# A change to a kernel

A Trainium2 kernel in Tile. Each change is traced through the code before it is run; then its result is given, and at the end why.

## The inputs

From the reference program:

~~~python
kernel_name = 'mk_adj_preln_d2_adj_512_3f3451'
def setup_inputs(seed: int = 0):
    np.random.seed(seed)
    _w = jnp.asarray
    def _rec_inputs():
        import jax
        import jax.numpy as jnp
        _gk = jax.random.key(seed)
        x = -0.0002928 + 1 * jax.random.normal(jax.random.fold_in(_gk, 1), (32, 512, 512), jnp.float32)
        _a = jax.random.bernoulli(jax.random.fold_in(_gk, 2), 0.0078125, (512, 512))
        _af = _a.astype(jnp.float32)
        adj = _af
        return x, adj
    x, adj = _rec_inputs()
    def _L0_gnn_setup():
        import jax, jax.numpy as jnp
        import numpy as np
        B, N, D, H = (4, 2048, 512, 8)
        HD = D // H
        key = jax.random.key(seed)
        ks = jax.random.split(key, 10)
        x = jax.random.normal(ks[0], (B, N, D), dtype=jnp.float32)
        adj = (jax.random.uniform(ks[1], (N, N)) < 0.1).astype(jnp.float32)
        s = 1.0 / np.sqrt(D)
        Wq = jax.random.normal(ks[2], (D, D), dtype=jnp.float32) * s
        Wk = jax.random.normal(ks[3], (D, D), dtype=jnp.float32) * s
        Wv = jax.random.normal(ks[4], (D, D), dtype=jnp.float32) * s
        Wo = jax.random.normal(ks[5], (D, D), dtype=jnp.float32) * s
        bq = jnp.zeros((D,), jnp.float32)
        bk = jnp.zeros((D,), jnp.float32)
        bv = jnp.zeros((D,), jnp.float32)
        bo = jnp.zeros((D,), jnp.float32)
        return {'x': x, 'adj': adj, 'Wq': Wq, 'bq': bq, 'Wk': Wk, 'bk': bk, 'Wv': Wv, 'bv': bv, 'Wo': Wo, 'bo': bo}
    _L0_gnn_all = _L0_gnn_setup()
    _L0_gnn_in = {k: v for k, v in _L0_gnn_all.items() if k in ('Wq', 'bq', 'Wk', 'bk', 'Wv', 'bv', 'Wo', 'bo', )}
    del _L0_gnn_all
    def _L1_gnn_setup():
        import jax, jax.numpy as jnp
        import numpy as np
        ALPHA = 0.2
        key = jax.random.key(seed)
        k0, k1, k2, k3 = jax.random.split(key, 4)
        B, N, C, F = (64, 1024, 512, 512)
        x = jax.random.normal(k0, (B, N, C), dtype=jnp.float32)
        W = jax.random.normal(k1, (C, F), dtype=jnp.float32) * (1.414 / np.sqrt(C + F))
        a = jax.random.normal(k2, (2 * F, 1), dtype=jnp.float32) * (1.414 / np.sqrt(2 * F + 1))
        beta = jnp.ones((1,), dtype=jnp.float32)
        mask = (jax.random.uniform(k3, (N, N)) < 0.3).astype(jnp.float32)
        return {'x': x, 'W': W, 'a': a, 'beta': beta, 'mask': mask}
    _L1_gnn_all = _L1_gnn_setup()
    _L1_gnn_in = {k: v for k, v in _L1_gnn_all.items() if k in ('W', 'a', 'beta', )}
    del _L1_gnn_all
    return {
        "x": x,
        "adj": adj,
        "L0_gnn_Wq": _L0_gnn_in["Wq"],
        "L0_gnn_bq": _L0_gnn_in["bq"],
        "L0_gnn_Wk": _L0_gnn_in["Wk"],
        "L0_gnn_bk": _L0_gnn_in["bk"],
        "L0_gnn_Wv": _L0_gnn_in["Wv"],
        "L0_gnn_bv": _L0_gnn_in["bv"],
        "L0_gnn_Wo": _L0_gnn_in["Wo"],
        "L0_gnn_bo": _L0_gnn_in["bo"],
        "L1_gnn_W": _L1_gnn_in["W"],
        "L1_gnn_a": _L1_gnn_in["a"],
        "L1_gnn_beta": _L1_gnn_in["beta"],
    }
~~~

## The kernel

This version passes the check below.

~~~python
from contextlib import ExitStack
import concourse.bass as bass
import concourse.tile as tile
from concourse import mybir
from concourse.bass import ts
from concourse.masks import make_identity
from concourse._compat import with_exitstack
F32 = mybir.dt.float32
BF16 = mybir.dt.bfloat16
I32 = mybir.dt.int32
AF = mybir.ActivationFunctionType
ALU = mybir.AluOpType
AX = mybir.AxisListType
PE_ONLY = {mybir.EngineType.PE}
P = 128
HD = 64
NEG = -1e9
EPS = 1e-5
ALPHA = 0.2
BIG = 3.0e38
LIM0 = 30.0
LIM1 = 40.0
GROUP = 8
def bcast_rows(ap, n):
    return bass.AP(tensor=ap.tensor, offset=ap.offset, ap=[[0, P], [1, n]])
@with_exitstack
def kernel_body(
    ctx: ExitStack,
    tc: tile.TileContext,
    x: bass.AP,
    adj: bass.AP,
    Wq: bass.AP,
    bq: bass.AP,
    Wk: bass.AP,
    bk: bass.AP,
    Wv: bass.AP,
    bv: bass.AP,
    Wo: bass.AP,
    bo: bass.AP,
    W: bass.AP,
    a: bass.AP,
    beta: bass.AP,
    out: bass.AP,
):
    nc = tc.nc
    B, N, D = x.shape
    T = N // P
    C = D // P
    NP = D // P
    const = ctx.enter_context(tc.tile_pool(name="const", bufs=1))
    def ctile(shape, name, dt=F32):
        return const.tile(shape, dt, name=name, tag=name)
    def load_w(ap, name):
        w = ctile([P, C, D], name)
        nc.scalar.dma_start(w, ap.rearrange("(c p) f -> p c f", p=P))
        return w
    wq, wk, wv = load_w(Wq, "wq"), load_w(Wk, "wk"), load_w(Wv, "wv")
    wo, w1 = load_w(Wo, "wo"), load_w(W, "w1")
    bq_c, bk_c, bv_c = ctile([P, C], "bq_c"), ctile([P, C], "bk_c"), ctile([P, C], "bv_c")
    for dst, src in ((bq_c, bq), (bk_c, bk), (bv_c, bv)):
        nc.gpsimd.dma_start(
            dst, bass.AP(tensor=src.tensor, offset=src.offset, ap=[[1, P], [P, C]]),
            allow_slow_non_contiguous=True,
        )
    beta_b = ctile([P, 1], "beta_b")
    nc.gpsimd.dma_start(beta_b, bcast_rows(beta, 1))
    ident = ctile([P, P], "ident")
    make_identity(nc, ident)
    ones = ctile([P, P], "ones")
    nc.gpsimd.memset(ones, 1.0)
    mhalf = ctile([P, T], "mhalf")
    nc.gpsimd.memset(mhalf, -0.5)
    adjT = ctile([P, T, N], "adjT", BF16)
    nmT = ctile([P, T, N], "nmT", BF16)
    edge8 = ctile([P, N], "edge8")
    wa1_r, wa2_r = ctile([P, D], "wa1_r"), ctile([P, D], "wa2_r")
    c_row = ctile([P, D], "c_row")
    qm, km = ctile([P, C, N], "qm", BF16), ctile([P, C, N], "km", BF16)
    bmax = ctile([P, N], "bmax")
    smax = ctile([P, 2 * T], "smax")
    bad = ctile([P, T], "bad")
    kv = ctile([P, C, 32], "kv", BF16)
    flag = ctile([1, 1], "flag", I32)
    def row_bcast(psum, work, col, name):
        dg = work.tile([P, T, P], F32, name="dg" + name, tag="dg", bufs=1)
        nc.vector.tensor_tensor(
            dg, ident.unsqueeze(1).to_broadcast([P, T, P]),
            col.unsqueeze(2).to_broadcast([P, T, P]), op=ALU.mult,
        )
        p = psum.tile([P, N], F32, name="pb" + name, tag="mm")
        nc.tensor.matmul(p, ones, dg.rearrange("p t n -> p (t n)"), start=True, stop=True)
        return p
    with tc.tile_pool(name="setup", bufs=1) as work, tc.tile_pool(
        name="setup_psum", bufs=2, space=bass.MemoryType.PSUM
    ) as psum:
        adj_sb = work.tile([P, T, N], F32, name="adj_sb", tag="adj_sb")
        nc.sync.dma_start(adj_sb, adj.rearrange("(t p) k -> p t k", p=P))
        deg = work.tile([P, T], F32, name="deg", tag="deg")
        nc.vector.tensor_reduce(deg, adj_sb, axis=AX.X, op=ALU.max)
        e0 = work.tile([P, T], F32, name="e0", tag="e0")
        nc.vector.tensor_scalar(e0, deg, 0.0, 1.0, op0=ALU.is_equal, op1=ALU.mult)
        sq = work.tile([P, T, N], F32, name="sq", tag="sq")
        nc.vector.scalar_tensor_tensor(sq, adj_sb, -1.0, adj_sb, op0=ALU.add, op1=ALU.mult)
        nc.vector.tensor_reduce(bad, sq, axis=AX.X, op=ALU.max, apply_absolute_value=True)
        pe0 = row_bcast(psum, work, e0, "e0")
        e0_r = work.tile([P, N], F32, name="e0_r", tag="e0_r")
        nc.scalar.copy(e0_r, pe0)
        nc.vector.tensor_scalar(edge8, e0_r, -(HD ** -0.5), HD ** -0.5, op0=ALU.mult, op1=ALU.add)
        for k in range(T):
            p = psum.tile([P, N], F32, name=f"pa_{k}", tag="mm")
            for t in range(T):
                nc.tensor.transpose(p[:, ts(t, P)], adj_sb[:, t, ts(k, P)], ident)
            nc.scalar.copy(adjT[:, k, :], p)
            m = work.tile([P, N], F32, name=f"m_{k}", tag="m", bufs=2)
            nc.vector.tensor_tensor(m, p, e0_r, op=ALU.max)
            nc.vector.tensor_scalar(nmT[:, k, :], m, -NEG, NEG, op0=ALU.mult, op1=ALU.add)
        wa = work.tile([P, 2, C], F32, name="wa", tag="wa")
        for g in range(2):
            ar = work.tile([P, D], F32, name=f"a_{g}", tag="ar", bufs=2)
            nc.gpsimd.dma_start(ar, bass.AP(tensor=a.tensor, offset=a.offset + g * D, ap=[[0, P], [1, D]]))
            for c in range(C):
                scr = work.tile([P, D], F32, name=f"scr_{g}_{c}", tag="scr", bufs=2)
                nc.vector.tensor_tensor_reduce(
                    scr, w1[:, c, :], ar, 1.0, 0.0,
                    op0=ALU.mult, op1=ALU.add, accum_out=wa[:, g, c : c + 1],
                )
        for g, dst in ((0, wa1_r), (1, wa2_r)):
            p = row_bcast(psum, work, wa[:, g, :], f"wa{g}")
            nc.scalar.copy(dst, p)
        nc.gpsimd.dma_start(c_row, bcast_rows(bo, D))
        p = psum.tile([P, D], F32, name="pc", tag="mm")
        for c in range(C):
            r = work.tile([P, P], F32, name=f"bvr_{c}", tag="bvr", bufs=2)
            nc.vector.tensor_copy(r, bv_c[:, c : c + 1].to_broadcast([P, P]))
            nc.tensor.matmul(p, r, wo[:, c, :], start=c == 0, stop=c == C - 1)
        nc.vector.tensor_add(c_row, c_row, p)
        nc.vector.memset(bmax, 0.0)
        nc.vector.memset(smax, 0.0)
        nc.vector.memset(kv, 0.0)
    fast = ExitStack()
    work = fast.enter_context(tc.tile_pool(name="work", bufs=2))
    psum = fast.enter_context(tc.tile_pool(name="psum", bufs=2, space=bass.MemoryType.PSUM))
    def wtile(shape, name, tag, bufs, dt=F32):
        return work.tile(shape, dt, name=name, tag=tag, bufs=bufs)
    def stats(src, t, u, mv, rstd):
        st = wtile([P, 6], f"st_{u}_{t}", "st", 4)
        nc.vector.bn_stats(st, src)
        nc.vector.bn_aggr(mv, st)
        nc.vector.tensor_scalar_add(rstd, mv[:, 1:2], EPS)
        nc.gpsimd.tensor_tensor(rstd, rstd, mhalf[:, 0:1], op=ALU.pow)
    def load(b):
        xs = []
        for t in range(T):
            r = wtile([P, D], f"x_{b}_{t}", "x", 4)
            nc.sync.dma_start(r, x[b, ts(t, P), :])
            xs.append(r)
        return xs
    def norm0(b, xs):
        for t in range(T):
            mv = wtile([P, 2], f"mv0_{b}_{t}", "mv0", 4)
            rstd = wtile([P, 1], f"rs0_{b}_{t}", "rs0", 4)
            stats(xs[t], t, f"a{b}", mv, rstd)
            nc.vector.tensor_scalar(
                xs[t], xs[t], mv[:, 0:1], rstd, op0=ALU.subtract, op1=ALU.mult
            )
    def turn(b, xs, hT, c):
        p = psum.tile([P, N], F32, name=f"pn_{b}_{c}", tag="mm")
        for t in range(T):
            nc.tensor.transpose(p[:, ts(t, P)], xs[t][:, ts(c, P)], ident)
        h = wtile([P, N], f"hT_{b}_{c}", "T", 12)
        nc.scalar.activation(h, p, AF.Relu)
        hT.append(h)
    def proj_q(b, hT, f, qT):
        p = psum.tile([P, N], F32, name=f"pq_{b}_{f}", tag="mm")
        for c in range(C):
            nc.tensor.matmul(p, wq[:, c, ts(f, P)], hT[c], start=c == 0, stop=c == C - 1)
        qf = wtile([P, N], f"qf_{b}_{f}", "qf", 1)
        nc.scalar.activation(qf, p, AF.Identity, bias=bq_c[:, f : f + 1])
        q = wtile([P, N], f"qT_{b}_{f}", "qT", 6)
        nc.gpsimd.tensor_tensor(q, qf, edge8, op=ALU.mult)
        bound(b, f, qm[:, f, :], p, bq_c[:, f : f + 1])
        qT.append(q)
    def proj_k(b, hT, f, kT):
        p = psum.tile([P, N], F32, name=f"pk_{b}_{f}", tag="mm")
        for c in range(C):
            nc.tensor.matmul(p, wk[:, c, ts(f, P)], hT[c], start=c == 0, stop=c == C - 1)
        k = wtile([P, N], f"kT_{b}_{f}", "kT", 6)
        nc.scalar.activation(k, p, AF.Identity, bias=bk_c[:, f : f + 1])
        bound(b, f, km[:, f, :], p, bk_c[:, f : f + 1])
        kT.append(k)
    def bound(b, f, m, p, bias):
        if b % GROUP == 0:
            nc.scalar.activation(m, p, AF.Abs, bias=bias)
        else:
            r = wtile([P, N], f"ab_{b}_{f}", "ab", 1, BF16)
            nc.scalar.activation(r, p, AF.Abs, bias=bias)
            nc.vector.tensor_tensor(m, m, r, op=ALU.max)
    def bound_rows(b):
        kx = wtile([P, C], f"kx_{b}", "kx", 1)
        nc.vector.tensor_reduce(kx, km, axis=AX.X, op=ALU.max)
        nc.vector.tensor_copy(kv[:HD, :, 0:1], kx[:HD].unsqueeze(2))
        nc.vector.tensor_copy(kv[HD:, :, 1:2], kx[HD:].unsqueeze(2))
    def bound_group(b):
        p = psum.tile([P, N], F32, name=f"pbd_{b}", tag="mm")
        for f in range(C):
            nc.tensor.matmul(p[ts(f, 32), :], kv[:, f, :], qm[:, f, :], start=True, stop=True)
        nc.vector.tensor_tensor(bmax, bmax, p, op=ALU.max)
    def proj_v(b, hT, t, v):
        p = psum.tile([P, D], F32, name=f"pv_{b}_{t}", tag="mm")
        for c in range(C):
            nc.tensor.matmul(p, hT[c][:, ts(t, P)], wv[:, c, :], start=c == 0, stop=c == C - 1)
        s = wtile([P, D], f"v_{b}_{t}", "v", 8)
        nc.scalar.copy(s, p)
        v.append(s)
    def scores(b, j, k, st):
        p = psum.tile([P, 2, N], F32, name=f"ps_{b}_{j}_{k}", tag="s")
        for s in range(2):
            rows = slice(s * HD, (s + 1) * HD)
            nc.tensor.matmul(
                p[:, s, :], st["kT"][j][rows, ts(k, P)], st["qT"][j][rows, :], start=True, stop=True
            )
        e = wtile([P, 2, N], f"e_{b}_{j}_{k}", "e", 6)
        nc.vector.tensor_tensor(
            e, p, nmT[:, k, :].unsqueeze(1).to_broadcast([P, 2, N]), op=ALU.add
        )
        nc.scalar.activation(e, e, AF.Exp)
        st["e"][j].append(e)
        if k == 1:
            st["es"][j] = wtile([P, 2, N], f"es_{b}_{j}", "es", 1)
        if k:
            one, es = (st["e"][j][0] if k == 1 else st["es"][j]), st["es"][j]
            for s in range(2):
                nc.gpsimd.tensor_tensor(es[:, s, :], one[:, s, :], e[:, s, :], op=ALU.add)
    def attend(b, j, st):
        po = psum.tile([P, N], F32, name=f"po_{b}_{j}", tag="o")
        e, v = st["e"][j], st["v"]
        for k in range(T):
            for s in range(2):
                nc.tensor.matmul(
                    po[s * HD : (s + 1) * HD, :],
                    v[k][:, (2 * j + s) * HD : (2 * j + s + 1) * HD],
                    e[k][:, s, :], start=k == 0, stop=k == T - 1,
                )
        pd = psum.tile([P, N], F32, name=f"pd_{b}_{j}", tag="o")
        for s in range(2):
            nc.tensor.matmul(
                pd[s * HD : (s + 1) * HD, :], ones[:, :HD], st["es"][j][:, s, :], start=True, stop=True
            )
        o = wtile([P, N], f"oT_{b}_{j}", "T", 12)
        nc.scalar.copy(o, po)
        rd = wtile([P, N], f"rd_{b}_{j}", "rd", 1)
        nc.vector.reciprocal(rd, pd)
        nc.gpsimd.tensor_tensor(o, o, rd, op=ALU.mult)
        st["oT"].append(o)
    def residual(b, st):
        st["x1"] = []
        for t in range(T):
            r = wtile([P, D], f"x1_{b}_{t}", "x1", 5)
            nc.sync.dma_start(r, x[b, ts(t, P), :])
            nc.gpsimd.tensor_tensor(r, r, c_row, op=ALU.add)
            st["x1"].append(r)
    def out_proj(b, t, st):
        p = psum.tile([P, D], F32, name=f"pw_{b}_{t}", tag="mm")
        for c in range(C):
            nc.tensor.matmul(
                p, st["oT"][c][:, ts(t, P)], wo[:, c, :], start=c == 0, stop=c == C - 1
            )
        x1 = st["x1"][t]
        nc.vector.tensor_tensor(x1, p, x1, op=ALU.add)
        mv = wtile([P, 2], f"mv1_{b}_{t}", "mv1", 4)
        rstd = wtile([P, 1], f"rs1_{b}_{t}", "rs1", 4)
        stats(x1, t, f"b{b}", mv, rstd)
        nb = wtile([P, 1], f"nb_{b}_{t}", "nb", 4)
        nc.vector.scalar_tensor_tensor(nb, mv[:, 0:1], -1.0, rstd, op0=ALU.mult, op1=ALU.mult)
        hn = wtile([P, D], f"hn_{b}_{t}", "hn", 4)
        nc.scalar.activation(hn, x1, AF.Relu, bias=nb, scale=rstd)
        st["hn"].append(hn)
        if t == 0:
            st["s12"] = wtile([P, 2, T], f"s12_{b}", "s12", 2)
        for g, r in ((0, wa1_r), (1, wa2_r)):
            scr = wtile([P, D], f"scr_{b}_{t}_{g}", "y", 2)
            nc.vector.tensor_tensor_reduce(
                scr, hn, r, 1.0, 0.0, op0=ALU.mult, op1=ALU.add,
                accum_out=st["s12"][:, g, t : t + 1],
            )
    def logits(b, st):
        s12 = st["s12"]
        sa = wtile([P, 2 * T], f"sa_{b}", "sa", 2)
        nc.scalar.activation(sa, s12.rearrange("p g t -> p (g t)"), AF.Abs)
        nc.vector.tensor_tensor(smax, smax, sa, op=ALU.max)
        p = row_bcast(psum, work, s12[:, 0, :], f"s1_{b}")
        for k in range(T):
            z = wtile([P, N], f"at_{b}_{k}", "at", 4)
            nc.vector.scalar_tensor_tensor(
                z, p, s12[:, 1, k : k + 1], adjT[:, k, :], op0=ALU.add, op1=ALU.mult
            )
            nc.vector.scalar_tensor_tensor(z, z, ALPHA, z, op0=ALU.mult, op1=ALU.max)
            nc.scalar.activation(z, z, AF.Exp)
            st["at"].append(z)
            if k == 1:
                st["as"] = wtile([P, N], f"as_{b}", "as", 1)
                nc.gpsimd.tensor_tensor(st["as"], st["at"][0], z, op=ALU.add)
            elif k > 1:
                nc.gpsimd.tensor_tensor(st["as"], st["as"], z, op=ALU.add)
    def diagonal(b, st):
        pd = psum.tile([P, T, HD], F32, name=f"pe_{b}", tag="mm")
        for t in range(T):
            nc.tensor.matmul(pd[:, t, :], st["as"][:, ts(t, P)], ones[:, :HD], start=True, stop=True)
        bd = wtile([P, T], f"bd_{b}", "bd", 2)
        nc.vector.tensor_scalar(bd, pd[:, :, 0], beta_b, 1.0, op0=ALU.mult, op1=ALU.mult)
        rd = wtile([P, T], f"rd1_{b}", "rd1", 2)
        nc.vector.reciprocal(rd, pd[:, :, 0])
        st["rd1"] = rd
        for k in range(T):
            d = st["at"][k][:, ts(k, P)]
            nc.vector.scalar_tensor_tensor(d, ident, bd[:, k : k + 1], d, op0=ALU.mult, op1=ALU.add)
    def gather(b, c, st):
        p = psum.tile([P, N], F32, name=f"pg_{b}_{c}", tag="mm")
        for k in range(T):
            nc.tensor.matmul(
                p, st["hn"][k][:, ts(c, P)], st["at"][k], start=k == 0, stop=k == T - 1
            )
        g = wtile([P, N], f"gT_{b}_{c}", "T", 12)
        nc.scalar.copy(g, p)
        st["gT"].append(g)
    def final(b, t, st):
        p = psum.tile([P, D], F32, name=f"py_{b}_{t}", tag="mm")
        for c in range(C):
            nc.tensor.matmul(
                p, st["gT"][c][:, ts(t, P)], w1[:, c, :], start=c == 0, stop=c == C - 1
            )
        r = st["rd1"][:, t : t + 1]
        y = wtile([P, D], f"y_{b}_{t}", "y", 2)
        nc.scalar.activation(y, p, AF.Exp, scale=r)
        nc.vector.tensor_scalar(y, y, 1.0, -1.0, op0=ALU.min, op1=ALU.add)
        nc.vector.scalar_tensor_tensor(y, p, r, y, op0=ALU.mult, op1=ALU.max)
        nc.gpsimd.tensor_tensor(y, y, st["x1"][t], op=ALU.add)
        nc.sync.dma_start(out[b, ts(t, P), :], y)
    states = {}
    def new_state(b):
        states[b] = {
            "x": load(b), "hT": [], "qT": [], "kT": [], "v": [], "e": [[] for _ in range(NP)], "es": {},
            "oT": [], "hn": [], "at": [], "gT": [],
        }
    def front_groups(b):
        s = states[b]
        for f in range(C):
            yield lambda f=f: proj_q(b, s["hT"], f, s["qT"])
            yield lambda f=f: proj_k(b, s["hT"], f, s["kT"])
        for t in range(T):
            yield lambda t=t: proj_v(b, s["hT"], t, s["v"])
    def dense(b):
        def of(n, make, count=4):
            if n is None:
                return [None] * count
            return [lambda i=i: make(n, i) for i in range(count)]
        nxt = b + 1 if b + 1 < B else None
        prev = b - 1 if 0 <= b - 1 < B else None
        old = b - 2 if b >= 2 else None
        s, so = states.get(prev), states.get(old)
        G = of(old, lambda n, c: gather(n, c, so))
        Y = of(old, lambda n, t: final(n, t, so))
        W = of(prev, lambda n, t: out_proj(n, t, s))
        F = list(front_groups(nxt)) if nxt is not None else [None] * 12
        V = F[8:]
        L = [(lambda: (new_state(b + 2), norm0(b + 2, states[b + 2]["x"]))) if b + 2 < B else None]
        lg = of(prev, lambda n, i: logits(n, s), 1)
        D = of(prev, lambda n, i: diagonal(n, s), 1)
        whole = nxt is not None and (nxt % GROUP == GROUP - 1 or nxt == B - 1)
        K = [(lambda: bound_rows(nxt)) if whole else None]
        Q = [(lambda: bound_group(nxt)) if whole else None]
        order = (
            G + [Y[0], F[0], Y[1], F[1], W[0], Y[2], W[1], F[2], W[2], Y[3], W[3], F[3], F[4]]
            + L + [F[5]] + lg + [F[6], F[7]] + K + [V[0], V[1]] + D + Q + [V[2], V[3]]
        )
        return [g for g in order if g is not None]
    def attention(b):
        s, units = states.get(b), []
        for j in range(NP):
            if s is not None:
                units.append(lambda j=j: (scores(b, j, 0, s), scores(b, j, 1, s)))
            if j or b - 1 in states:
                units.append(
                    (lambda j=j: attend(b, j - 1, s)) if j
                    else (lambda: attend(b - 1, NP - 1, states[b - 1]))
                )
            if s is None:
                break
            units.append(lambda j=j: (scores(b, j, 2, s), scores(b, j, 3, s)))
        return units
    with tc.manual_schedule(engines=PE_ONLY):
        new_state(0)
        norm0(0, states[0]["x"])
        for c in range(C):
            turn(0, states[0]["x"], states[0]["hT"], c)
        if B > 1:
            new_state(1)
            norm0(1, states[1]["x"])
        for g in front_groups(0):
            g()
        for b in range(B + 2):
            if b + 1 < B:
                for c in range(C):
                    turn(b + 1, states[b + 1]["x"], states[b + 1]["hT"], c)
            units, groups = attention(b), dense(b)
            if 1 <= b <= B:
                residual(b - 1, states[b - 1])
            n, done = max(len(units), 1), 0
            for i in range(n):
                if units:
                    units[i]()
                upto = len(groups) * (i + 1) // n
                for g in groups[done:upto]:
                    g()
                done = upto
            states.pop(b - 2, None)
    fast.close()
    with tc.tile_pool(name="judge", bufs=1) as work, tc.tile_pool(
        name="judge_psum", bufs=1, space=bass.MemoryType.PSUM
    ) as psum:
        m = work.tile([P, 4], F32, name="m", tag="m")
        nc.vector.tensor_reduce(m[:, 0:1], bmax, axis=AX.X, op=ALU.max)
        nc.vector.tensor_reduce(
            m[:, 1:3], smax.rearrange("p (g t) -> p g t", g=2), axis=AX.X, op=ALU.max
        )
        nc.vector.tensor_reduce(m[:, 3:4], bad, axis=AX.X, op=ALU.max)
        mT = psum.tile([4, P], F32, name="mT", tag="mT")
        nc.tensor.transpose(mT, m, ident)
        r = work.tile([4, 1], F32, name="r", tag="r")
        nc.vector.tensor_reduce(r, mT, axis=AX.X, op=ALU.max)
        rT = psum.tile([1, 4], F32, name="rT", tag="rT")
        nc.tensor.transpose(rT, r, ident[:4, :4])
        q = work.tile([1, 4], F32, name="q", tag="q")
        nc.vector.tensor_copy(q, rT)
        nc.vector.tensor_scalar(q[:, 0:1], q[:, 0:1], LIM0 / HD ** -0.5, 1.0, op0=ALU.is_gt, op1=ALU.mult)
        nc.vector.tensor_add(q[:, 1:2], q[:, 1:2], q[:, 2:3])
        nc.vector.tensor_scalar(q[:, 1:2], q[:, 1:2], LIM1, 1.0, op0=ALU.is_gt, op1=ALU.mult)
        nc.vector.tensor_scalar(q[:, 3:4], q[:, 3:4], 0.0, 1.0, op0=ALU.is_gt, op1=ALU.mult)
        nc.vector.tensor_add(q[:, 0:1], q[:, 0:1], q[:, 1:2])
        nc.vector.tensor_add(q[:, 0:1], q[:, 0:1], q[:, 3:4])
        nc.vector.tensor_copy(flag, q[:, 0:1])
    again = nc.values_load(flag[0:1, 0:1], min_val=0, max_val=3,
                           skip_runtime_bounds_check_because="a sum of three comparisons")
    with tc.If(again > 0):
        general_path(
            tc, x, adj, out, beta_b, ident, mhalf, (wq, wk, wv, wo, w1),
            (bq_c, bk_c), (bv, bo, a),
        )
def general_path(tc, x, adj, out, beta_b, ident, mhalf, weights, cols, rows):
    nc = tc.nc
    B, N, D = x.shape
    T = N // P
    C = D // P
    wq, wk, wv, wo, w1 = weights
    bq_c, bk_c = cols
    with ExitStack() as ctx:
        work = ctx.enter_context(tc.tile_pool(name="gwork", bufs=1))
        psum = ctx.enter_context(tc.tile_pool(name="gpsum", bufs=1, space=bass.MemoryType.PSUM))
        def wt(shape, name):
            return work.tile(shape, F32, name="g_" + name, tag="g_" + name)
        def pt(shape, name):
            return psum.tile(shape, F32, name="g_" + name, tag="g_p" + name[:2])
        bv_b, bo_b = wt([P, D], "bv"), wt([P, D], "bo")
        nc.sync.dma_start(bv_b, bcast_rows(rows[0], D))
        nc.sync.dma_start(bo_b, bcast_rows(rows[1], D))
        adj_sb, nmask = wt([P, T, N], "adj"), wt([P, T, N], "nmask")
        nc.sync.dma_start(adj_sb, adj.rearrange("(t p) k -> p t k", p=P))
        nc.vector.tensor_scalar(nmask, adj_sb, -1.0, 1.0, op0=ALU.mult, op1=ALU.add)
        nc.vector.tensor_scalar_mul(nmask, nmask, NEG)
        wa, wa2 = wt([P, 2, C], "wa"), wt([P, C, P], "wa2")
        scr = wt([P, D], "scr")
        for g in range(2):
            ar = wt([P, D], f"ar{g}")
            nc.sync.dma_start(ar, bass.AP(tensor=rows[2].tensor, offset=rows[2].offset + g * D, ap=[[0, P], [1, D]]))
            for c in range(C):
                nc.vector.tensor_tensor_reduce(
                    scr, w1[:, c, :], ar, 1.0, 0.0,
                    op0=ALU.mult, op1=ALU.add, accum_out=wa[:, g, c : c + 1],
                )
        for c in range(C):
            nc.vector.tensor_copy(wa2[:, c, :], wa[:, 1, c : c + 1].to_broadcast([P, P]))
        xt, xn, hT = wt([P, T, D], "x"), wt([P, T, D], "xn"), wt([P, C, N], "hT")
        qT, kT, v = wt([P, C, N], "qT"), wt([P, C, N], "kT"), wt([P, T, D], "v")
        pr, prT, oT = wt([P, T, N], "pr"), wt([P, T, N], "prT"), wt([P, C, N], "oT")
        mv, rstd, st = wt([P, T, 2], "mv"), wt([P, T], "rstd"), wt([P, 6], "st")
        mx, den, s1 = wt([P, T], "mx"), wt([P, T], "den"), wt([P, T], "s1")
        def norm_relu_T():
            for t in range(T):
                nc.vector.bn_stats(st, xt[:, t, :])
                nc.vector.bn_aggr(mv[:, t, :], st)
            nc.vector.tensor_scalar_add(rstd, mv[:, :, 1], EPS)
            nc.gpsimd.tensor_tensor(rstd, rstd, mhalf, op=ALU.pow)
            for t in range(T):
                nc.vector.tensor_scalar(
                    xn[:, t, :], xt[:, t, :], mv[:, t, 0:1], rstd[:, t : t + 1],
                    op0=ALU.subtract, op1=ALU.mult,
                )
            turned(xn, hT, AF.Relu)
        def turned(src, dst, func):
            for k in range(T):
                p = pt([P, N], "tr")
                for t in range(T):
                    nc.tensor.transpose(p[:, ts(t, P)], src[:, t, ts(k, P)], ident)
                nc.scalar.activation(dst[:, k, :], p, func)
        def tok(lhs, w, t):
            p = pt([P, D], "mm")
            for c in range(C):
                nc.tensor.matmul(p, lhs[:, c, ts(t, P)], w[:, c, :], start=c == 0, stop=c == C - 1)
            return p
        with tc.For_i(0, B, 1) as b:
            xb = x[bass.ds(b, 1)].rearrange("o (t p) d -> p (o t) d", p=P)
            nc.sync.dma_start(xt, xb)
            norm_relu_T()
            for f in range(C):
                for w, bias, dst in ((wq, bq_c, qT), (wk, bk_c, kT)):
                    p = pt([P, N], "mm")
                    for c in range(C):
                        nc.tensor.matmul(p, w[:, c, ts(f, P)], hT[:, c, :], start=c == 0, stop=c == C - 1)
                    scale = HD ** -0.5 if dst is qT else 1.0
                    nc.vector.tensor_scalar(
                        dst[:, f, :], p, bias[:, f : f + 1], scale, op0=ALU.add, op1=ALU.mult
                    )
            for t in range(T):
                p = tok(hT, wv, t)
                nc.vector.tensor_add(v[:, t, :], p, bv_b)
            for h in range(D // HD):
                j, s = divmod(h, 2)
                head = slice(s * HD, (s + 1) * HD)
                for t in range(T):
                    p = pt([P, N], "sc")
                    nc.tensor.matmul(p, qT[head, j, ts(t, P)], kT[head, j, :], start=True, stop=True)
                    nc.vector.tensor_tensor_reduce(
                        pr[:, t, :], p, nmask[:, t, :], -1.0, BIG,
                        op0=ALU.add, op1=ALU.min, accum_out=mx[:, t : t + 1],
                    )
                    nc.scalar.activation(
                        pr[:, t, :], pr[:, t, :], AF.Exp, bias=mx[:, t : t + 1], scale=-1.0,
                        accum_out=den[:, t : t + 1],
                    )
                    nc.vector.reciprocal(den[:, t : t + 1], den[:, t : t + 1])
                    nc.vector.tensor_scalar(
                        pr[:, t, :], pr[:, t, :], den[:, t : t + 1], 1.0, op0=ALU.mult, op1=ALU.mult
                    )
                turned(pr, prT, AF.Copy)
                p = pt([P, N], "o")
                for k in range(T):
                    nc.tensor.matmul(
                        p[head, :], v[:, k, ts(h, HD)], prT[:, k, :], start=k == 0, stop=k == T - 1
                    )
                nc.scalar.copy(oT[head, j, :], p[head, :])
            for t in range(T):
                p = tok(oT, wo, t)
                nc.vector.tensor_add(xt[:, t, :], xt[:, t, :], bo_b)
                nc.vector.tensor_add(xt[:, t, :], p, xt[:, t, :])
            norm_relu_T()
            ps2 = pt([P, N], "s2")
            for c in range(C):
                nc.tensor.matmul(ps2, wa2[:, c, :], hT[:, c, :], start=c == 0, stop=c == C - 1)
            for t in range(T):
                p = pt([P, 1], "sc")
                for c in range(C):
                    nc.tensor.matmul(p, hT[:, c, ts(t, P)], wa[:, 0, c : c + 1], start=c == 0, stop=c == C - 1)
                nc.vector.tensor_copy(s1[:, t : t + 1], p)
            for t in range(T):
                e = pr[:, t, :]
                nc.scalar.activation(e, ps2, AF.Identity, bias=s1[:, t : t + 1])
                nc.vector.scalar_tensor_tensor(e, e, ALPHA, e, op0=ALU.mult, op1=ALU.max)
                nc.vector.tensor_tensor_reduce(
                    e, e, adj_sb[:, t, :], 1.0, -BIG,
                    op0=ALU.mult, op1=ALU.max, accum_out=mx[:, t : t + 1],
                )
                nc.vector.tensor_scalar_mul(mx[:, t : t + 1], mx[:, t : t + 1], -1.0)
                nc.scalar.activation(
                    e, e, AF.Exp, bias=mx[:, t : t + 1], accum_out=den[:, t : t + 1]
                )
                nc.vector.reciprocal(den[:, t : t + 1], den[:, t : t + 1])
                p = tok(hT, w1, t)
                nc.scalar.copy(v[:, t, :], p)
            turned(pr, prT, AF.Copy)
            for t in range(T):
                p = pt([P, D], "o")
                for k in range(T):
                    nc.tensor.matmul(p, prT[:, k, ts(t, P)], v[:, k, :], start=k == 0, stop=k == T - 1)
                nc.vector.tensor_scalar(
                    xn[:, t, :], v[:, t, :], beta_b, 1.0, op0=ALU.mult, op1=ALU.mult
                )
                y = xn[:, t, :]
                nc.vector.scalar_tensor_tensor(
                    y, p, den[:, t : t + 1], y, op0=ALU.mult, op1=ALU.add
                )
                nc.vector.tensor_scalar_min(scr, y, 0.0)
                nc.scalar.activation(scr, scr, AF.Exp)
                nc.vector.scalar_tensor_tensor(y, y, 0.0, xt[:, t, :], op0=ALU.max, op1=ALU.add)
                nc.vector.scalar_tensor_tensor(y, scr, -1.0, y, op0=ALU.add, op1=ALU.add)
            nc.sync.dma_start(out[bass.ds(b, 1)].rearrange("o (t p) d -> p (o t) d", p=P), xn)
_INS = [
    "x", "adj", "L0_gnn_Wq", "L0_gnn_bq", "L0_gnn_Wk", "L0_gnn_bk", "L0_gnn_Wv", "L0_gnn_bv",
    "L0_gnn_Wo", "L0_gnn_bo", "L1_gnn_W", "L1_gnn_a", "L1_gnn_beta",
]
_OUTS = [((32, 512, 512), "float32")]
def kernel(**inputs):
    import numpy as _np
    import concourse.bacc as _bacc
    import concourse.tile as _tile
    from concourse import mybir as _mybir
    from concourse.bass_utils import run_bass_kernel_spmd as _run
    nc = _bacc.Bacc("TRN2", target_bir_lowering=False, num_devices=1)
    arrays, args = {}, []
    for name in _INS:
        a = _np.ascontiguousarray(inputs[name])
        arrays[f"in_{name}_dram"] = a
        args.append(nc.dram_tensor(f"in_{name}_dram", a.shape, _mybir.dt.from_np(a.dtype), kind="ExternalInput").ap())
    for i, (shape, dtype) in enumerate(_OUTS):
        dt = _mybir.dt.from_np(_np.dtype(dtype))
        args.append(nc.dram_tensor(f"out_{i}_dram", shape, dt, kind="ExternalOutput").ap())
    with _tile.TileContext(nc) as tc:
        kernel_body(tc, *args)
    r = _run(nc, [arrays], core_ids=[0])
    got = tuple(r.results[0][f"out_{i}_dram"] for i in range(len(_OUTS)))
    return got[0]
~~~

## The check

Each version is built for the chip and then run in the instruction-level simulator with its race detector on. The run must end, and the outputs must be finite and agree with the reference within bounds. A version can fail by a data race, a semaphore race, a deadlock, NaN or inf, wrong values, a read of memory that it has not written, or a refusal by the build. The simulator fills memory that was never written with NaN and refuses most reads of bytes that still belong to an earlier tile. Tile gives a tile its slot at its first write; tiles of one tag take their slots in the order in which the code first writes them, while other ready work may be reordered; a deadlock over slots is found when the kernel is built.

## Change 1, to the kernel above

~~~diff
--- before.py
+++ after.py
@@ -18,9 +18,8 @@
 EPS = 1e-5
 ALPHA = 0.2
 BIG = 3.0e38
-LIM0 = 30.0
-LIM1 = 40.0
-GROUP = 8
+VS = 2.0 ** 60
+RMAX = 2.0 ** 60
 def bcast_rows(ap, n):
     return bass.AP(tensor=ap.tensor, offset=ap.offset, ap=[[0, P], [1, n]])
 @with_exitstack
@@ -50,12 +49,9 @@
     const = ctx.enter_context(tc.tile_pool(name="const", bufs=1))
     def ctile(shape, name, dt=F32):
         return const.tile(shape, dt, name=name, tag=name)
-    def load_w(ap, name):
-        w = ctile([P, C, D], name)
+    wq, wk, wv, wo, w1 = (ctile([P, C, D], n) for n in ("wq", "wk", "wv", "wo", "w1"))
+    def load_w(w, ap):
         nc.scalar.dma_start(w, ap.rearrange("(c p) f -> p c f", p=P))
-        return w
-    wq, wk, wv = load_w(Wq, "wq"), load_w(Wk, "wk"), load_w(Wv, "wv")
-    wo, w1 = load_w(Wo, "wo"), load_w(W, "w1")
     bq_c, bk_c, bv_c = ctile([P, C], "bq_c"), ctile([P, C], "bk_c"), ctile([P, C], "bv_c")
     for dst, src in ((bq_c, bq), (bk_c, bk), (bv_c, bv)):
         nc.gpsimd.dma_start(
@@ -75,11 +71,10 @@
     edge8 = ctile([P, N], "edge8")
     wa1_r, wa2_r = ctile([P, D], "wa1_r"), ctile([P, D], "wa2_r")
     c_row = ctile([P, D], "c_row")
-    qm, km = ctile([P, C, N], "qm", BF16), ctile([P, C, N], "km", BF16)
-    bmax = ctile([P, N], "bmax")
-    smax = ctile([P, 2 * T], "smax")
+    fin = ctile([P, T, 2], "fin")
+    dmax = ctile([P, 2, T], "dmax")
+    rsum = ctile([P, B, NP], "rsum")
     bad = ctile([P, T], "bad")
-    kv = ctile([P, C, 32], "kv", BF16)
     flag = ctile([1, 1], "flag", I32)
     def row_bcast(psum, work, col, name):
         dg = work.tile([P, T, P], F32, name="dg" + name, tag="dg", bufs=1)
@@ -90,58 +85,63 @@
         p = psum.tile([P, N], F32, name="pb" + name, tag="mm")
         nc.tensor.matmul(p, ones, dg.rearrange("p t n -> p (t n)"), start=True, stop=True)
         return p
-    with tc.tile_pool(name="setup", bufs=1) as work, tc.tile_pool(
-        name="setup_psum", bufs=2, space=bass.MemoryType.PSUM
-    ) as psum:
-        adj_sb = work.tile([P, T, N], F32, name="adj_sb", tag="adj_sb")
-        nc.sync.dma_start(adj_sb, adj.rearrange("(t p) k -> p t k", p=P))
-        deg = work.tile([P, T], F32, name="deg", tag="deg")
-        nc.vector.tensor_reduce(deg, adj_sb, axis=AX.X, op=ALU.max)
-        e0 = work.tile([P, T], F32, name="e0", tag="e0")
-        nc.vector.tensor_scalar(e0, deg, 0.0, 1.0, op0=ALU.is_equal, op1=ALU.mult)
-        sq = work.tile([P, T, N], F32, name="sq", tag="sq")
-        nc.vector.scalar_tensor_tensor(sq, adj_sb, -1.0, adj_sb, op0=ALU.add, op1=ALU.mult)
-        nc.vector.tensor_reduce(bad, sq, axis=AX.X, op=ALU.max, apply_absolute_value=True)
-        pe0 = row_bcast(psum, work, e0, "e0")
-        e0_r = work.tile([P, N], F32, name="e0_r", tag="e0_r")
-        nc.scalar.copy(e0_r, pe0)
-        nc.vector.tensor_scalar(edge8, e0_r, -(HD ** -0.5), HD ** -0.5, op0=ALU.mult, op1=ALU.add)
-        for k in range(T):
-            p = psum.tile([P, N], F32, name=f"pa_{k}", tag="mm")
-            for t in range(T):
-                nc.tensor.transpose(p[:, ts(t, P)], adj_sb[:, t, ts(k, P)], ident)
-            nc.scalar.copy(adjT[:, k, :], p)
-            m = work.tile([P, N], F32, name=f"m_{k}", tag="m", bufs=2)
-            nc.vector.tensor_tensor(m, p, e0_r, op=ALU.max)
-            nc.vector.tensor_scalar(nmT[:, k, :], m, -NEG, NEG, op0=ALU.mult, op1=ALU.add)
-        wa = work.tile([P, 2, C], F32, name="wa", tag="wa")
-        for g in range(2):
-            ar = work.tile([P, D], F32, name=f"a_{g}", tag="ar", bufs=2)
-            nc.gpsimd.dma_start(ar, bass.AP(tensor=a.tensor, offset=a.offset + g * D, ap=[[0, P], [1, D]]))
-            for c in range(C):
-                scr = work.tile([P, D], F32, name=f"scr_{g}_{c}", tag="scr", bufs=2)
-                nc.vector.tensor_tensor_reduce(
-                    scr, w1[:, c, :], ar, 1.0, 0.0,
-                    op0=ALU.mult, op1=ALU.add, accum_out=wa[:, g, c : c + 1],
-                )
-        for g, dst in ((0, wa1_r), (1, wa2_r)):
-            p = row_bcast(psum, work, wa[:, g, :], f"wa{g}")
-            nc.scalar.copy(dst, p)
-        nc.gpsimd.dma_start(c_row, bcast_rows(bo, D))
-        p = psum.tile([P, D], F32, name="pc", tag="mm")
-        for c in range(C):
-            r = work.tile([P, P], F32, name=f"bvr_{c}", tag="bvr", bufs=2)
-            nc.vector.tensor_copy(r, bv_c[:, c : c + 1].to_broadcast([P, P]))
-            nc.tensor.matmul(p, r, wo[:, c, :], start=c == 0, stop=c == C - 1)
-        nc.vector.tensor_add(c_row, c_row, p)
-        nc.vector.memset(bmax, 0.0)
-        nc.vector.memset(smax, 0.0)
-        nc.vector.memset(kv, 0.0)
+    nc.vector.memset(fin, 0.0)
+    nc.vector.memset(dmax, 0.0)
     fast = ExitStack()
     work = fast.enter_context(tc.tile_pool(name="work", bufs=2))
     psum = fast.enter_context(tc.tile_pool(name="psum", bufs=2, space=bass.MemoryType.PSUM))
     def wtile(shape, name, tag, bufs, dt=F32):
         return work.tile(shape, dt, name=name, tag=tag, bufs=bufs)
+    adj_sb = []
+    def load_adj():
+        for t in range(T):
+            r = wtile([P, N], f"adj_{t}", "at", 4)
+            nc.sync.dma_start(r, adj[ts(t, P), :])
+            adj_sb.append(r)
+    def edges():
+        e0 = wtile([P, T], "e0", "e0", 1)
+        for t in range(T):
+            nc.vector.tensor_reduce(e0[:, t : t + 1], adj_sb[t], axis=AX.X, op=ALU.max)
+        nc.vector.tensor_scalar(e0, e0, 0.0, 1.0, op0=ALU.is_equal, op1=ALU.mult)
+        pe0 = row_bcast(psum, work, e0, "e0")
+        nc.vector.tensor_scalar(edge8, pe0, -(HD ** -0.5), HD ** -0.5, op0=ALU.mult, op1=ALU.add)
+    def masks():
+        for k in range(T):
+            p = psum.tile([P, N], F32, name=f"pa_{k}", tag="mm")
+            for t in range(T):
+                nc.tensor.transpose(p[:, ts(t, P)], adj_sb[t][:, ts(k, P)], ident)
+            nc.scalar.copy(adjT[:, k, :], p)
+            m = wtile([P, N], f"m_{k}", "y", 3)
+            nc.vector.tensor_scalar(m, edge8, -(HD ** 0.5), 1.0, op0=ALU.mult, op1=ALU.add)
+            nc.vector.tensor_tensor(m, p, m, op=ALU.max)
+            nc.vector.tensor_scalar(nmT[:, k, :], m, -NEG, NEG, op0=ALU.mult, op1=ALU.add)
+        for t in range(T):
+            sq = wtile([P, N], f"sq_{t}", "y", 3)
+            nc.vector.scalar_tensor_tensor(sq, adj_sb[t], -1.0, adj_sb[t], op0=ALU.add, op1=ALU.mult)
+            nc.vector.tensor_reduce(
+                bad[:, t : t + 1], sq, axis=AX.X, op=ALU.max, apply_absolute_value=True
+            )
+    def row_constants():
+        nc.gpsimd.dma_start(c_row, bcast_rows(bo, D))
+        p = psum.tile([P, D], F32, name="pc", tag="mm")
+        for c in range(C):
+            r = wtile([P, P], f"bvr_{c}", "y", 3)
+            nc.vector.tensor_copy(r, bv_c[:, c : c + 1].to_broadcast([P, P]))
+            nc.tensor.matmul(p, r, wo[:, c, :], start=c == 0, stop=c == C - 1)
+        nc.vector.tensor_add(c_row, c_row, p)
+        wa = wtile([P, 2, C], "wa", "wa", 1)
+        for g in range(2):
+            ar = wtile([P, D], f"a_{g}", "x1", 6)
+            nc.gpsimd.dma_start(ar, bass.AP(tensor=a.tensor, offset=a.offset + g * D, ap=[[0, P], [1, D]]))
+            for c in range(C):
+                scr = wtile([P, D], f"scr_{g}_{c}", "y", 3)
+                nc.vector.tensor_tensor_reduce(
+                    scr, w1[:, c, :], ar, 1.0, 0.0,
+                    op0=ALU.mult, op1=ALU.add, accum_out=wa[:, g, c : c + 1],
+                )
+        for g, dst in ((0, wa1_r), (1, wa2_r)):
+            p = row_bcast(psum, work, wa[:, g, :], f"wa{g}")
+            nc.scalar.copy(dst, p)
     def stats(src, t, u, mv, rstd):
         st = wtile([P, 6], f"st_{u}_{t}", "st", 4)
         nc.vector.bn_stats(st, src)
@@ -174,11 +174,10 @@
         p = psum.tile([P, N], F32, name=f"pq_{b}_{f}", tag="mm")
         for c in range(C):
             nc.tensor.matmul(p, wq[:, c, ts(f, P)], hT[c], start=c == 0, stop=c == C - 1)
-        qf = wtile([P, N], f"qf_{b}_{f}", "qf", 1)
-        nc.scalar.activation(qf, p, AF.Identity, bias=bq_c[:, f : f + 1])
         q = wtile([P, N], f"qT_{b}_{f}", "qT", 6)
-        nc.gpsimd.tensor_tensor(q, qf, edge8, op=ALU.mult)
-        bound(b, f, qm[:, f, :], p, bq_c[:, f : f + 1])
+        nc.vector.scalar_tensor_tensor(
+            q, p, bq_c[:, f : f + 1], edge8, op0=ALU.add, op1=ALU.mult
+        )
         qT.append(q)
     def proj_k(b, hT, f, kT):
         p = psum.tile([P, N], F32, name=f"pk_{b}_{f}", tag="mm")
@@ -186,31 +185,13 @@
             nc.tensor.matmul(p, wk[:, c, ts(f, P)], hT[c], start=c == 0, stop=c == C - 1)
         k = wtile([P, N], f"kT_{b}_{f}", "kT", 6)
         nc.scalar.activation(k, p, AF.Identity, bias=bk_c[:, f : f + 1])
-        bound(b, f, km[:, f, :], p, bk_c[:, f : f + 1])
         kT.append(k)
-    def bound(b, f, m, p, bias):
-        if b % GROUP == 0:
-            nc.scalar.activation(m, p, AF.Abs, bias=bias)
-        else:
-            r = wtile([P, N], f"ab_{b}_{f}", "ab", 1, BF16)
-            nc.scalar.activation(r, p, AF.Abs, bias=bias)
-            nc.vector.tensor_tensor(m, m, r, op=ALU.max)
-    def bound_rows(b):
-        kx = wtile([P, C], f"kx_{b}", "kx", 1)
-        nc.vector.tensor_reduce(kx, km, axis=AX.X, op=ALU.max)
-        nc.vector.tensor_copy(kv[:HD, :, 0:1], kx[:HD].unsqueeze(2))
-        nc.vector.tensor_copy(kv[HD:, :, 1:2], kx[HD:].unsqueeze(2))
-    def bound_group(b):
-        p = psum.tile([P, N], F32, name=f"pbd_{b}", tag="mm")
-        for f in range(C):
-            nc.tensor.matmul(p[ts(f, 32), :], kv[:, f, :], qm[:, f, :], start=True, stop=True)
-        nc.vector.tensor_tensor(bmax, bmax, p, op=ALU.max)
     def proj_v(b, hT, t, v):
         p = psum.tile([P, D], F32, name=f"pv_{b}_{t}", tag="mm")
         for c in range(C):
             nc.tensor.matmul(p, hT[c][:, ts(t, P)], wv[:, c, :], start=c == 0, stop=c == C - 1)
         s = wtile([P, D], f"v_{b}_{t}", "v", 8)
-        nc.scalar.copy(s, p)
+        nc.scalar.mul(s, p, VS)
         v.append(s)
     def scores(b, j, k, st):
         p = psum.tile([P, 2, N], F32, name=f"ps_{b}_{j}_{k}", tag="s")
@@ -226,7 +207,7 @@
         nc.scalar.activation(e, e, AF.Exp)
         st["e"][j].append(e)
         if k == 1:
-            st["es"][j] = wtile([P, 2, N], f"es_{b}_{j}", "es", 1)
+            st["es"][j] = wtile([P, 2, N], f"es_{b}_{j}", "es", 2)
         if k:
             one, es = (st["e"][j][0] if k == 1 else st["es"][j]), st["es"][j]
             for s in range(2):
@@ -248,14 +229,16 @@
             )
         o = wtile([P, N], f"oT_{b}_{j}", "T", 12)
         nc.scalar.copy(o, po)
-        rd = wtile([P, N], f"rd_{b}_{j}", "rd", 1)
+        rd = wtile([P, N], f"rd_{b}_{j}", "rd", 2)
         nc.vector.reciprocal(rd, pd)
+        junk = wtile([P, N], f"rj_{b}_{j}", "rj", 1)
+        nc.scalar.activation(junk, rd, AF.Copy, accum_out=rsum[:, b, j : j + 1])
         nc.gpsimd.tensor_tensor(o, o, rd, op=ALU.mult)
         st["oT"].append(o)
     def residual(b, st):
         st["x1"] = []
         for t in range(T):
-            r = wtile([P, D], f"x1_{b}_{t}", "x1", 5)
+            r = wtile([P, D], f"x1_{b}_{t}", "x1", 6)
             nc.sync.dma_start(r, x[b, ts(t, P), :])
             nc.gpsimd.tensor_tensor(r, r, c_row, op=ALU.add)
             st["x1"].append(r)
@@ -266,8 +249,10 @@
                 p, st["oT"][c][:, ts(t, P)], wo[:, c, :], start=c == 0, stop=c == C - 1
             )
         x1 = st["x1"][t]
-        nc.vector.tensor_tensor(x1, p, x1, op=ALU.add)
-        mv = wtile([P, 2], f"mv1_{b}_{t}", "mv1", 4)
+        nc.vector.scalar_tensor_tensor(x1, p, 1.0 / VS, x1, op0=ALU.mult, op1=ALU.add)
+        if t == 0:
+            st["mv"] = wtile([P, T, 2], f"mv1_{b}", "mv1", 2)
+        mv = st["mv"][:, t, :]
         rstd = wtile([P, 1], f"rs1_{b}_{t}", "rs1", 4)
         stats(x1, t, f"b{b}", mv, rstd)
         nb = wtile([P, 1], f"nb_{b}_{t}", "nb", 4)
@@ -278,16 +263,13 @@
         if t == 0:
             st["s12"] = wtile([P, 2, T], f"s12_{b}", "s12", 2)
         for g, r in ((0, wa1_r), (1, wa2_r)):
-            scr = wtile([P, D], f"scr_{b}_{t}_{g}", "y", 2)
+            scr = wtile([P, D], f"scr_{b}_{t}_{g}", "y", 3)
             nc.vector.tensor_tensor_reduce(
                 scr, hn, r, 1.0, 0.0, op0=ALU.mult, op1=ALU.add,
                 accum_out=st["s12"][:, g, t : t + 1],
             )
     def logits(b, st):
         s12 = st["s12"]
-        sa = wtile([P, 2 * T], f"sa_{b}", "sa", 2)
-        nc.scalar.activation(sa, s12.rearrange("p g t -> p (g t)"), AF.Abs)
-        nc.vector.tensor_tensor(smax, smax, sa, op=ALU.max)
         p = row_bcast(psum, work, s12[:, 0, :], f"s1_{b}")
         for k in range(T):
             z = wtile([P, N], f"at_{b}_{k}", "at", 4)
@@ -311,6 +293,9 @@
         rd = wtile([P, T], f"rd1_{b}", "rd1", 2)
         nc.vector.reciprocal(rd, pd[:, :, 0])
         st["rd1"] = rd
+        nc.vector.scalar_tensor_tensor(fin, st["mv"], 0.0, fin, op0=ALU.mult, op1=ALU.add)
+        nc.vector.tensor_tensor(dmax[:, 0, :], dmax[:, 0, :], pd[:, :, 0], op=ALU.max)
+        nc.vector.tensor_tensor(dmax[:, 1, :], dmax[:, 1, :], rd, op=ALU.max)
         for k in range(T):
             d = st["at"][k][:, ts(k, P)]
             nc.vector.scalar_tensor_tensor(d, ident, bd[:, k : k + 1], d, op0=ALU.mult, op1=ALU.add)
@@ -330,7 +315,7 @@
                 p, st["gT"][c][:, ts(t, P)], w1[:, c, :], start=c == 0, stop=c == C - 1
             )
         r = st["rd1"][:, t : t + 1]
-        y = wtile([P, D], f"y_{b}_{t}", "y", 2)
+        y = wtile([P, D], f"y_{b}_{t}", "y", 3)
         nc.scalar.activation(y, p, AF.Exp, scale=r)
         nc.vector.tensor_scalar(y, y, 1.0, -1.0, op0=ALU.min, op1=ALU.add)
         nc.vector.scalar_tensor_tensor(y, p, r, y, op0=ALU.mult, op1=ALU.max)
@@ -366,13 +351,13 @@
         L = [(lambda: (new_state(b + 2), norm0(b + 2, states[b + 2]["x"]))) if b + 2 < B else None]
         lg = of(prev, lambda n, i: logits(n, s), 1)
         D = of(prev, lambda n, i: diagonal(n, s), 1)
-        whole = nxt is not None and (nxt % GROUP == GROUP - 1 or nxt == B - 1)
-        K = [(lambda: bound_rows(nxt)) if whole else None]
-        Q = [(lambda: bound_group(nxt)) if whole else None]
-        order = (
-            G + [Y[0], F[0], Y[1], F[1], W[0], Y[2], W[1], F[2], W[2], Y[3], W[3], F[3], F[4]]
-            + L + [F[5]] + lg + [F[6], F[7]] + K + [V[0], V[1]] + D + Q + [V[2], V[3]]
-        )
+        if b == B:
+            order = G + W + Y[:2] + lg + Y[2:] + D + [judge]
+        else:
+            order = (
+                G + [Y[0], F[0], Y[1], F[1], W[0], Y[2], W[1], F[2], W[2], Y[3], W[3], F[3], F[4]]
+                + L + [F[5]] + lg + [F[6], F[7]] + V[:2] + D + V[2:]
+            )
         return [g for g in order if g is not None]
     def attention(b):
         s, units = states.get(b), []
@@ -388,16 +373,41 @@
                 break
             units.append(lambda j=j: (scores(b, j, 2, s), scores(b, j, 3, s)))
         return units
+    def judge():
+        ok = wtile([P, T, 6], "ok", "ok", 1)
+        nc.vector.tensor_scalar(ok[:, :, 0:2], fin, 0.0, 1.0, op0=ALU.is_equal, op1=ALU.mult)
+        nc.vector.tensor_scalar(
+            ok[:, :, 2:4], dmax.rearrange("p g t -> p t g"), RMAX, 1.0, op0=ALU.is_le, op1=ALU.mult
+        )
+        nc.vector.tensor_scalar(ok[:, :, 4], bad, 0.0, 1.0, op0=ALU.is_equal, op1=ALU.mult)
+        rm = wtile([P, NP], "rm", "rm", 1)
+        nc.vector.tensor_reduce(rm, rsum.rearrange("p b j -> p j b"), axis=AX.X, op=ALU.max)
+        nc.vector.tensor_scalar(ok[:, :, 5], rm, RMAX, 1.0, op0=ALU.is_le, op1=ALU.mult)
+        okm = wtile([P, 1], "okm", "okm", 1)
+        nc.vector.tensor_reduce(okm, ok, axis=AX.XY, op=ALU.min)
+        p = psum.tile([1, 1], F32, name="pok", tag="mm")
+        nc.tensor.matmul(p, okm, ones[:, 0:1], start=True, stop=True)
+        nc.vector.tensor_scalar(flag, p, P - 0.5, 1.0, op0=ALU.is_lt, op1=ALU.mult)
     with tc.manual_schedule(engines=PE_ONLY):
+        load_w(wq, Wq)
         new_state(0)
+        load_adj()
+        for w, ap in ((wk, Wk), (wv, Wv), (wo, Wo), (w1, W)):
+            load_w(w, ap)
         norm0(0, states[0]["x"])
         for c in range(C):
             turn(0, states[0]["x"], states[0]["hT"], c)
+        edges()
+        first = list(front_groups(0))
+        for g in first[:4]:
+            g()
         if B > 1:
             new_state(1)
             norm0(1, states[1]["x"])
-        for g in front_groups(0):
+        masks()
+        for g in first[4:]:
             g()
+        row_constants()
         for b in range(B + 2):
             if b + 1 < B:
                 for c in range(C):
@@ -415,32 +425,8 @@
                 done = upto
             states.pop(b - 2, None)
     fast.close()
-    with tc.tile_pool(name="judge", bufs=1) as work, tc.tile_pool(
-        name="judge_psum", bufs=1, space=bass.MemoryType.PSUM
-    ) as psum:
-        m = work.tile([P, 4], F32, name="m", tag="m")
-        nc.vector.tensor_reduce(m[:, 0:1], bmax, axis=AX.X, op=ALU.max)
-        nc.vector.tensor_reduce(
-            m[:, 1:3], smax.rearrange("p (g t) -> p g t", g=2), axis=AX.X, op=ALU.max
-        )
-        nc.vector.tensor_reduce(m[:, 3:4], bad, axis=AX.X, op=ALU.max)
-        mT = psum.tile([4, P], F32, name="mT", tag="mT")
-        nc.tensor.transpose(mT, m, ident)
-        r = work.tile([4, 1], F32, name="r", tag="r")
-        nc.vector.tensor_reduce(r, mT, axis=AX.X, op=ALU.max)
-        rT = psum.tile([1, 4], F32, name="rT", tag="rT")
-        nc.tensor.transpose(rT, r, ident[:4, :4])
-        q = work.tile([1, 4], F32, name="q", tag="q")
-        nc.vector.tensor_copy(q, rT)
-        nc.vector.tensor_scalar(q[:, 0:1], q[:, 0:1], LIM0 / HD ** -0.5, 1.0, op0=ALU.is_gt, op1=ALU.mult)
-        nc.vector.tensor_add(q[:, 1:2], q[:, 1:2], q[:, 2:3])
-        nc.vector.tensor_scalar(q[:, 1:2], q[:, 1:2], LIM1, 1.0, op0=ALU.is_gt, op1=ALU.mult)
-        nc.vector.tensor_scalar(q[:, 3:4], q[:, 3:4], 0.0, 1.0, op0=ALU.is_gt, op1=ALU.mult)
-        nc.vector.tensor_add(q[:, 0:1], q[:, 0:1], q[:, 1:2])
-        nc.vector.tensor_add(q[:, 0:1], q[:, 0:1], q[:, 3:4])
-        nc.vector.tensor_copy(flag, q[:, 0:1])
-    again = nc.values_load(flag[0:1, 0:1], min_val=0, max_val=3,
-                           skip_runtime_bounds_check_because="a sum of three comparisons")
+    again = nc.values_load(flag[0:1, 0:1], min_val=0, max_val=1,
+                           skip_runtime_bounds_check_because="a comparison")
     with tc.If(again > 0):
         general_path(
             tc, x, adj, out, beta_b, ident, mhalf, (wq, wk, wv, wo, w1),
~~~

### Trace

1. The hunks in order.
- Constants: `LIM0`, `LIM1` and `GROUP` go; `VS` and `RMAX` come.
- Weights: five tiles are made at once and loaded later by `load_w(w, ap)` on the scalar queue.
- Const pool: `qm`, `km`, `bmax`, `smax` and `kv` go; `fin` [P,4,2], `dmax` [P,2,4] and `rsum` [P,32,4] come.
- The setup pools go. `load_adj` (tag "at"), `edges`, `masks` (tag "y") and `row_constants` (tags "y", "x1", "wa") take over inside the work pool.
- `proj_q`: one vector instruction replaces three. The `bound*` helpers go. `proj_v` scales by `VS`.
- "es" 1→2, "rd" 1→2, new "rj" 1 with `accum_out` into `rsum`, "x1" 5→6, "y" 2→3, "mv1" now [P,T,2] with 2 slots.
- `out_proj` multiplies by `1.0 / VS`; `logits` loses `smax`; `diagonal` updates `fin` and `dmax`.
- `dense`: a separate order for `b == B`, ending in `judge`. The prologue is reordered and the flag comes from `judge`.

2. SBUF space, in bytes per partition. Const: five weights 40960, `ident` and `ones` 1024, `adjT` and `nmT` 8192, `edge8` 2048, `wa1_r` and `wa2_r` 4096, `c_row` 2048, `rsum` 512, nine small tiles at 32 = 288. Sum 59168.
Work: dg 2048, x 8192, T 24576, qT 12288, kT 12288, v 16384, e 24576, es 8192, rd 4096, rj 2048, x1 12288, hn 8192, y 6144, at 8192, as 2048 = 151552, plus small tiles 1120. Sum 152672.
Together 211840 against about 212,800. It fits with about 1,000 bytes left. The version before sums to 69120 + 143392 = 212512, so use shrinks.

3. PSUM: "mm" 2 banks, "s" 2 × 2 banks, "o" 2 banks, 8 in all. The setup and judge pools are gone and `pok` uses "mm". No growth.

4. Are the masks the same? `edge8` = (1 - e0)/8, so `m` = -8·edge8 + 1 = e0 exactly, then max with the transposed adjacency as before. `e0` is filled one column per t before `is_equal`. `row_bcast` needs `ident` and `ones`, both written earlier. Values match.

5. Does the `VS` scaling overflow? v is of order 1, so `s` is about 1.2e18. Sums over at most 512 keys with exps of order 1 stay below about 1e22, far under 3e38. `c_row` enters `x1` unscaled and p is multiplied by 2^-60, an exact power of two. The bias of v sits in `c_row` only, so nothing is scaled twice.

6. New operands. `proj_q` reads one PSUM tensor `p`, a [P,1] scalar and `edge8` from SBUF on VectorE: one PSUM tensor input, which the Trainium skill's PSUM page permits. The `dmax` update reads SBUF and one PSUM slice. `junk`, `rd` and `rsum` are SBUF operands of ScalarE. GpSimd keeps no PSUM operand. These close.

7. `judge` inputs: `rsum[:, b, j]` is written by `attend` for b 0..31 and j 0..3. The last, `attend(31, 3)`, is the only unit at b = 32, and units[0]() precedes the groups holding `judge`. `bad` comes from `masks`; `fin` and `dmax` are memset. All six columns of `ok` are written: 0:2, 2:4, 4 and 5. With 128 good partitions, p = 128 and 128 < 127.5 is false, so flag = 0. No unwritten read.

8. Prologue slots. "at": the four `adj_t` tiles are last read in `masks`, before `logits(0)` needs them. "y": m_0..3, sq_0..3 and bvr_0..3 are short-lived; bvr_3 waits for the matmul of bvr_0, which is earlier on PE. "x1": a_0 and a_1 take two slots, `residual(0)` the other four. "mm": `pa_k` is drained by a scalar copy and a vector max that wait on nothing later. No cycle.

9. Steady order, middle trip b = 10. `residual(9)` asks for x1_9_0..3 while x1_8_0..3 are live until `final(8, t)`. Six slots leave two free, for x1_9_0 and x1_9_1. x1_9_2 needs `final(8, 0)` done and x1_9_3 needs `final(8, 1)` done. The order has Y[0], Y[1] before W[0], and W[2] later still. In PE's order every wait points backwards, so it runs.

10. Trip b = 32, where the order is `G + W + Y[:2] + lg + Y[2:] + D + [judge]`. Here old = 30 and prev = 31. Can W[2] and W[3] finish before Y[0]?
- `residual(31, ...)` is traced before the units. x1_30_0..3 are live, because `nc.gpsimd.tensor_tensor(y, y, st["x1"][t], op=ALU.add)` in `final(30, t)` is still to come. The x1_29 tiles were released by `final(29, t)` at b = 31. So x1_31_0 and x1_31_1 get slots; the first write of x1_31_2, its `dma_start`, waits for `final(30, 0)`, and that of x1_31_3 for `final(30, 1)`.
- W[0], W[1]: pw_31_0 and pw_31_1 take the two "mm" slots and are drained by the vector add, since their `x1` exist.
- W[2]: pw_31_2 takes a slot. The matmuls need no `x1`. Its only reader is `nc.vector.scalar_tensor_tensor(x1, p, 1.0 / VS, x1, ...)`, which needs x1_31_2.
- W[3]: pw_31_3 takes the other slot and waits for x1_31_3.
- Y[0]: py_30_0, tag "mm", needs one of those slots released.

11. Does anything else break that ring? It reads: py_30_0 waits for pw_31_2's release; that waits for the vector add; that for the x1_31_2 load; that for an "x1" slot; that for the gpsimd add of `final(30, 0)`; that for py_30_0. "mm" has exactly `bufs=2` from the pool. PE is under `manual_schedule`, so W precedes Y there, and within tag "mm" first writes follow code order anyway, so py_30_0 cannot overtake pw_31_2. No other holder of "x1" exists to release: 4 + 2 = 6 slots, all taken by x1_30_0..3 (awaiting final) and x1_31_0..1 (needed by `final(31)` at b = 33). The ring is closed on every schedule. Eight "x1" slots would be wanted by this order.

12. Remaining places. At b = 33 prev is None and old = 31, so the default order filters to G and Y, which is sound. "hn", "at", "mv1" and "s12" at b = 32 are freed by G or by the previous trip's diagonal, so they add no further ring.

13. Weighing: arithmetic, space, operand legality and initial writes hold. The tail order puts all four out projections before the first `final`, with two "mm" slots and six "x1" slots. That wait cycle is certain and would be met when slots are assigned at build, before any value is computed. The forecast is a deadlock.

Verdict before the run: it deadlocks (chance of passing: 4 in 100).

### Result

The version deadlocked.

~~~text
DeadlockException: Deadlock detected!
Tile x1_31_2_17788 (needed by I-17789, InstDMACopy from kernel.py::242) is waiting for a slot of tag 'x1' of pool 'work' (bufs=6); all of that tag's slots are held by x1_30_0_17376, x1_30_1_17379, x1_30_2_17382, x1_30_3_17385, x1_31_0_17782, x1_31_1_17785.
Tile py_30_0_17923 (needed by I-17924, InstMatmult from kernel.py::314) is waiting for a slot of tag 'mm' of pool 'psum' (bufs=2); all of that tag's slots are held by pw_31_2_17883, pw_31_3_17903.
If the tiles on a line above must be live at the same time, raise bufs= for their tag or give some of them another tag.
  line 602, in kernel: with _tile.TileContext(nc) as tc:
~~~

## Trying a fix

Steps 10 and 11 found this fault: `x1_31_2` waits among six "x1" slots held by `x1_30_0..3` and `x1_31_0..1`, while `py_30_0` waits for the two "mm" slots of `pw_31_2` and `pw_31_3`. `Y[:2]` must precede `W[2:]`; six slots then suffice.

~~~diff
--- before.py
+++ after.py
@@ -353,5 +353,5 @@
         D = of(prev, lambda n, i: diagonal(n, s), 1)
         if b == B:
-            order = G + W + Y[:2] + lg + Y[2:] + D + [judge]
+            order = G + W[:2] + Y[:2] + W[2:] + lg + Y[2:] + D + [judge]
         else:
             order = (
~~~

W[0] and W[1] use the x1 tiles that have slots and then release "mm". `final(30, 0)` and `final(30, 1)` follow, releasing the two "x1" slots that W[2] and W[3] need. "hn" and "at" are released after G, and "y" tiles drain in order. Slot counts and space are unchanged. What remains is a fault in numerics or in `judge`, such as its `AX.XY` reduction, that the build error hid; this risk is small. Chance of passing: 89 in 100.

The patched version passed the check.

The pass confirms the cause; the patched version was not run on a chip. The patch cures the fault by moving `Y[:2]` between `W[:2]` and `W[2:]`. The words that `Y[:2]` must precede `W[2:]` are stricter than the slots ask: Y[0] has to precede W[2] and Y[1] has to precede W[3], but Y[1] could also follow W[2]. It gives up the choice to issue all four out projections before the first `final`. The order for other trips already keeps Y[0] before W[2] and Y[1] before W[3]. The small doubts about numerics and `AX.XY` did not come true under this check.

## Why change 1 failed

The rule that decides the case comes from the check's description: tiles of one tag are first written in code order, so a later "mm" tile cannot go ahead of an earlier one whose reader is blocked. Before the change one order served every trip, and in it Y[0] and Y[1] stood before W[0], and Y[2] before W[1], so the stage that frees "x1" came before the stage that waits for it.

On a chip. The build stops while the instructions are being ordered, so no program exists and nothing reaches a chip.

The trace in hindsight. The forecast of the trace was right; steps 10 and 11 decided it.

Step 1, "one vector instruction replaces three": when b is not a multiple of 8, the removed code issues four, since `bound` adds an Abs activation and a max.

Step 12, "freed by G or by the previous trip's diagonal": with two slots each, mv1_31 waits for mv1_29, last read by `diagonal(29)`, and s12_31 for s12_29, last read by `logits(29)`. Both ran at b = 30, two trips back. The conclusion of no further ring there stands.

Step 11 wants eight "x1" slots for the failing order, and that figure holds because of tag "y" as well. With seven, x1_31_3 would still wait for `final(30, 0)`, whose y_30_0 may first be written only after the two scr tiles of W[3], and those wait for x1_31_3. The same order of "y" is why the patch has to put Y[0] before W[2], and Y[1] before W[3].

The byte sums of step 2 recount correctly. The patched version keeps pools, arithmetic and `judge`, so its pass settles the doubts on space, unwritten reads and values under this check.

To carry over. When a change gives the last trip of a software pipeline its own order, walk that trip with the slot counts of every shared tag: here each `final` that frees an "x1" slot must come before the out projection that waits for that slot, since both share the tags "mm" and "y".
